# A change to a kernel

A Trainium2 kernel in raw Bass. Each change is traced through the code before it is run; then its result is given, and at the end why.

## The inputs

From the reference program:

~~~python
kernel_name = 'mk_decoder_preln_d2_seqx_r4_6f22cf'
~~~

The reference program's inputs, by name, type and shape:

~~~text
x: float32 [2, 512, 512]
ctx_2048: float32 [2, 1024, 512]
L0_attn_W_in: float32 [2048, 512]
L0_attn_conv_w: float32 [1024, 1024]
L0_attn_W_x: float32 [160, 1024]
L0_attn_W_dt: float32 [1024, 128]
L0_attn_b_dt: float32 [1024]
L0_attn_D: float32 [1024]
L0_attn_W_out: float32 [512, 1024]
L0_xattn_wq: float32 [512, 512]
L0_xattn_bq: float32 [512]
L0_xattn_wkv: float32 [1024, 512]
L0_xattn_bkv: float32 [1024]
L0_xattn_wp: float32 [512, 512]
L0_xattn_bp: float32 [512]
L0_ffn_sw1: float32 [256, 512]
L0_ffn_swg: float32 [256, 512]
L0_ffn_sw2: float32 [512, 256]
L0_ffn_rw1: float32 [16, 256, 128]
L0_ffn_rwg: float32 [16, 256, 128]
L0_ffn_rw2: float32 [16, 128, 256]
L0_ffn_Wg: float32 [16, 512]
L0_ffn_Wdown: float32 [128, 512]
L0_ffn_Wup: float32 [512, 128]
L0_ffn_biases: float32 [16]
L1_attn_qkv_w: float32 [6144, 512]
L1_attn_out_w: float32 [512, 2048]
L1_attn_gate_w: float32 [2048, 512]
L1_attn_norm_w: float32 [2048]
L1_xattn_Wq: float32 [512, 512]
L1_xattn_Wg: float32 [512, 512]
L1_xattn_bg: float32 [512]
L1_xattn_Wkv: float32 [1024, 512]
L1_xattn_Wo: float32 [512, 512]
L1_ffn_gate_w: float32 [2048, 512]
L1_ffn_up_w: float32 [2048, 512]
L1_ffn_down_w: float32 [512, 2048]
~~~

## The kernel

This version passes the check below. Parts that the changes do not touch are left out, as marked.

~~~python
import numpy as np
import concourse.bass as bass
from concourse import mybir
F32 = mybir.dt.float32
BF16 = mybir.dt.bfloat16
U32 = mybir.dt.uint32
F32R = mybir.dt.float32r
ALU = mybir.AluOpType
ACT = mybir.ActivationFunctionType
AX = mybir.AxisListType
P = 128
TOK, DM = 1024, 512
# ... lines 13 to 153 left out
def norm_and_split(c, tag, high, low):
    aggr_done, rstd_done, normed = c.sem(f"{tag}_aggr_done"), c.sem(f"{tag}_rstd_done"), c.sem(f"{tag}_normed")
    turn_and_split(c, tag, high, low, (aggr_done, rstd_done, normed))
def turn_and_split(c, tag, high, low, norm=None):
    nc = c.nc
    turned, high_done, low_done = c.sem(f"{tag}_turned"), c.sem(f"{tag}_high_done"), c.sem(f"{tag}_low_done")
    def tile_of(part, t):
        return part[:, :, t * P:(t + 1) * P]
    with nc.Block() as block:
# ... lines 163 to 167 left out
        def _(dve):
            if norm:
                layernorm_dve(c, tag, *norm)
            for t in range(TT):
                dve.wait_ge(high_done, t + 1)
                nc.vector.tensor_tensor(tile_of(low, t), c.ps[:, t, :].rearrange("p (k t) -> p k t", k=KD),
                                        tile_of(high, t).bitcast(F32), ALU.subtract).then_inc(low_done, 1)
            dve.wait_ge(low_done, TT)
# ... lines 176 to 216 left out
def mixer(c):
# ... lines 218 to 236 left out
    x_low = [c.at(f"a_x_low{n}", [P, KD, BANK], F32R, kb) for n, kb in enumerate((196, 188))]
# ... lines 238 to 242 left out
    high, low, half_set = c.sem("a_high"), c.sem("a_low"), c.sem("a_half_set")
# ... lines 244 to 285 left out
    B_SPLITS = [(in_k, start.wkT[:], [w[:] for w in start.wk_parts]),
# ... lines 287 to 289 left out
    with nc.Block() as block:
        @block.sync
        def _(sp):
# ... lines 293 to 301 left out
            sp.wait_ge(low, len(SPLITS))
# ... lines 303 to 316 left out
        def _(pe):
# ... lines 318 to 320 left out
            for q in range(FIRST):
                pe.wait_ge(low, 2 * (q + 1))
# ... lines 323 to 327 left out
            for m in range(KD):
                for k in range(KI):
                    if k % KHALF == 0:
                        pe.wait_ge(low, 2 * FIRST + 1 + k // KHALF)
# ... lines 332 to 340 left out
            for j, (n, m) in enumerate(JOBS):
# ... lines 342 to 374 left out
        def _(act):
            for loaded, src, dst in SPLITS:
                act.wait_ge(loaded, 16)
                nc.scalar.activation(dst[0], src, ACT.Copy).then_inc(high, 1)
# ... lines 379 to 395 left out
            for j, (n, m) in enumerate(JOBS):
# ... lines 397 to 412 left out
            for loaded, src, dst in B_SPLITS:
                act.wait_ge(loaded, 16)
                nc.scalar.activation(dst[0], src, ACT.Copy).then_inc(b_high, 1)
# ... lines 416 to 424 left out
        def _(dve):
            for i, (_, src, dst) in enumerate(SPLITS):
                dve.wait_ge(high, i + 1)
                nc.vector.tensor_tensor(dst[1], src, dst[0].bitcast(F32), ALU.subtract).then_inc(low, 1)
# ... lines 429 to 445 left out
            for j, (n, m) in enumerate(JOBS):
# ... lines 447 to 485 left out
                def low_start(i):
                    dve.wait_ge(b_high, i + 1)
                    _, src, dst = B_SPLITS[i]
                    nc.vector.tensor_tensor(dst[1], src, dst[0].bitcast(F32), ALU.subtract).then_inc(b_low, 1)
# ... lines 490 to 504 left out
def int8_rows(c, tag, src, ints, scale, n, start=None):
    nc, dve = c.nc, c.nc.vector
    step = c.sem(f"{tag}_step")
    inv = c.at(f"{tag}_inv", [P, n], F32, 50.5)
    nc.vector.tensor_reduce(scale[:], src[:], AX.X, ALU.max, apply_absolute_value=True).then_inc(step, 1)
    dve.wait_ge(step, 1)
    nc.vector.tensor_scalar(scale[:], scale[:], 1.0 / 127.0, 1e-8, ALU.mult, ALU.max).then_inc(step, 1)
    dve.wait_ge(step, 2)
    nc.vector.reciprocal(inv[:], scale[:]).then_inc(step, 1)
    dve.wait_ge(step, 3)
    for j in range(n):
        nc.vector.tensor_scalar(src[:, j, :], src[:, j, :], inv[:, j:j + 1], ROUND, ALU.mult, ALU.add).then_inc(step, 1)
    for j in range(n):
        dve.wait_ge(step, 4 + j)
        last = nc.vector.tensor_scalar(ints[:, j, :], src[:, j, :], -ROUND, None, ALU.add)
# ... lines 520 to 560 left out
def cross_attention(c):
# ... lines 562 to 581 left out
    kS = [c.at(f"b_kS{i}", [P, 4, KEYS], F32R, kb) for i, kb in enumerate((116, 132))]
    qS = [c.at(f"b_qS{i}", [P, 4, BANK], F32R, kb) for i, kb in enumerate((148, 168))]
# ... lines 584 to 615 left out
    SOURCES = ([(xq, xqF, t) for t in range(TT)] + [(wq_int, wqT, m) for m in range(KD)]
# ... lines 617 to 642 left out
    LEAD, TURN_AT = 6, 12
# ... lines 644 to 648 left out
    for slot in range(2 * NSS + 5):
        g, here = slot // SLOTS, len(JOBS)
        if g + 1 < NG and slot % SLOTS == (TURN_AT if g else 13):
# ... lines 652 to 666 left out
    STEPS_AT = {4 * SLOTS + at: step for at, step in
                [(4 + t, ("maxima", t)) for t in range(4)] + [(8, ("scales", 0))] + [(9 + t, ("rounded", t)) for t in range(4)]
                + [(at, ("residual", t)) for t, at in enumerate((21, 23, 25, 29))]
                + [(at, ("stats", t)) for t, at in enumerate((31, 33, 37, 39))]
# ... lines 671 to 689 left out
    def split_rows(sp, g, h):
        s_, rows = g % 2, slice(h * DH, (h + 1) * DH)
        for place, part in enumerate((0, 0, 1)):
            sp.dma_start(kS[s_][place * DH:(place + 1) * DH, h, :].bitcast(F32),
                         k_parts[rows, part, :].bitcast(F32)).then_inc(in_st[s_][h], 16)
        for place, part in enumerate((0, 1, 0)):
# ... lines 696 to 731 left out
    def split_group(pool, g, part):
# ... lines 733 to 739 left out
        src, parts = ((k, k_parts), (q, q_parts))[part % 2]
        if part < 2:
            nc.gpsimd.tensor_copy(parts[:, 0, :], src).then_inc(split_done, 1)
        else:
            pool.wait_ge(split_done, 2 + 4 * (g - 1) + part - 1)
            nc.gpsimd.tensor_tensor(parts[:, 1, :], src, parts[:, 0, :].bitcast(F32), ALU.subtract).then_inc(split_done, 1)
    QJOBS = 2 * KD
    FIRST_AT = {n: list(range(lo, hi)) for n, lo, hi in ((4, 0, 2), (5, 2, 8), (6, 8, 14), (7, 14, 17))}
    with nc.Block() as block:
# ... lines 749 to 802 left out
        def _(pe):
# ... lines 804 to 821 left out
            def turn(j):
                src, _, m = SOURCES[j]
# ... lines 824 to 831 left out
                for k in range(KD):
                    last = nc.tensor.transpose(turned_bank(j)[:, k, :], src[:, m, k * P:(k + 1) * P], c.identb[:])
# ... lines 834 to 868 left out
            for n in range(4, NC):
                units = [(keys, m) for m in range(KD)] + [(values, i) for i in range(PER)]
                jobs = list(FIRST_AT[n])
                for at, (product, i) in enumerate(units):
# ... lines 873 to 1122 left out
        def _(dve):
# ... lines 1124 to 1196 left out
            for n in range(4, NC):
                jobs = list(FIRST_AT[n])
                units = [(None, m) for m in range(KD)] + [(move_value, i) for i in range(PER)]
                for at, (move, i) in enumerate(units):
# ... lines 1201 to 1214 left out
            def rounded(t):
# ... lines 1216 to 1238 left out
            def step(kind, t):
# ... lines 1240 to 1244 left out
                elif kind == "rounded":
                    dve.wait_ge(v_ready, 16)
                    rounded(t)
# ... lines 1248 to 1290 left out
            for slot, here in enumerate(JOBS_AT):
                for j in here:
                    job(j)
                if slot in STEPS_AT:
                    step(*STEPS_AT[slot])
# ... lines 1296 to 1300 left out
            for t in range(4, TT):
                rounded(t)
# ... lines 1303 to 1320 left out
class ExpertsHead:
    E, LAT, HID, SCALE = 16, 128, 256, 2.5
    KH = HID // P
    def __init__(self, c):
        self.c = c
        E, LAT, HID, KH = self.E, self.LAT, self.HID, self.KH
# ... lines 1327 to 1350 left out
        self.w_row = [c.at(f"c_w_row{i}", [P, TOK], F32, kb) for i, kb in enumerate((52, 56))]
# ... lines 1352 to 1356 left out
        self.logit_done, self.prob_done, self.step = (c.sem(f"c_{n}") for n in ("logit_done", "prob_done", "step"))
# ... lines 1358 to 1376 left out
    def load_up(self, sp, which):
        dst, src, loaded = ((self.r1T, "c_r1T", self.in_r1), (self.rgT, "c_rgT", self.in_rg))[which]
        sp.dma_start(dst[:], self.c.dram[src].rearrange("e p n -> p e n")).then_inc(loaded, 16)
# ... lines 1380 to 1443 left out
    def high_weights(self, act, i):
        loaded, src, dst = self.splits[i]
        act.wait_ge(loaded, 16)
        self.c.nc.scalar.activation(dst[0], src, ACT.Copy).then_inc(self.r_high, 1)
# ... lines 1448 to 1465 left out
    def low_weights(self, dve, i):
        _, src, dst = self.splits[i]
        dve.wait_ge(self.r_high, i + 1)
        self.c.nc.vector.tensor_tensor(dst[1], src, dst[0].bitcast(F32), ALU.subtract).then_inc(self.r_low, 1)
    def route(self, dve):
        nc, E, step = self.c.nc, self.E, self.step
        prob, sel, rest, top, total, w = self.prob, self.sel, self.rest, self.top, self.total, self.w
        done = [0]
        def chained(ins):
            done[0] += 1
            ins.then_inc(step, 1)
            dve.wait_ge(step, done[0])
# ... lines 1478 to 1497 left out
def expert_programs(c, head):
    nc = c.nc
    E, LAT, KH = head.E, head.LAT, head.KH
    r1_parts, rg_parts, r2_parts, xl_parts = head.r1_parts, head.rg_parts, head.r2_parts, head.xl_parts
    relu, sq = head.relu, head.sq
    HR, LATE = 4, 2
    h = [c.at(f"c_h{i}", [P, BANK], F32, kb) for i, kb in enumerate((128, 130, 176, 178))]
# ... lines 1505 to 1577 left out
    def gpsimd(pool):
        for j, (e, n, m) in enumerate(UP):
# ... lines 1580 to 1583 left out
    def vector(dve):
# ... lines 1585 to 1589 left out
        for j, (e, n, m) in enumerate(UP):
# ... lines 1591 to 1608 left out
class GatedTensors:
    def __init__(self, c):
# ... lines 1611 to 1627 left out
        self.g_high = [c.at(f"e_g_high{n}", [P, KD, BANK], F32R, kb) for n, kb in enumerate((157, 181))]
# ... lines 1629 to 1729 left out
def linear_attention(c):
# ... lines 1731 to 1745 left out
    w3_parts = [take(f"w3_{part}", [P, 3, KD, P], F32R, 6) for part in ("high", "low")]
# ... lines 1747 to 1757 left out
    ga_parts = [take(f"ga_{part}", [P, SG, TOK], F32R, 8) for part in ("high", "low")]
# ... lines 1759 to 1762 left out
    FR, FSLOTS = 2, 3
# ... lines 1764 to 1780 left out
    f_step, f_scaled, f_ratio, f_rounded, f_rows = (c.sem(f"d_f_{n}") for n in ("step", "scaled", "ratio", "rounded", "rows"))
# ... lines 1782 to 1788 left out
    step, zeroed = c.sem("d_step"), c.sem("d_zeroed")
# ... lines 1790 to 1803 left out
    def pair_weights(sp, p):
        for i, name in enumerate(("d_wq", "d_wk", "d_wg")):
# ... lines 1806 to 1845 left out
    with nc.Block() as block:
# ... lines 1847 to 2070 left out
        def _(act):
            def pair(p, first=0, last=6):
                j = first_job(p)
                for i in range(first, last):
# ... lines 2075 to 2077 left out
                    src = c.ps[:, (j + i) % 2, :]
# ... lines 2079 to 2085 left out
                    if i < 4:
                        dst = (qF, kF)[part][:, tok]
                        nc.scalar.activation(dst, src, ACT.Silu).then_inc(proj_moved, 1)
                    else:
                        nc.scalar.activation(ga[:, p % 2, tok], src, ACT.Sigmoid).then_inc(proj_moved, 1)
# ... lines 2091 to 2158 left out
            for i, (loaded, count, raw, parts) in enumerate(c_splits):
# ... lines 2160 to 2191 left out
        def _(dve):
            nc.vector.memset(S[:], 0.0).then_inc(step, 1)
            nc.vector.memset(ones[:], 1.0)
            dve.wait_ge(step, 1)
            dve.wait_ge(in_c, 48)
            steps = [1]
            f_steps = [0]
            def weight_scales(u):
                src = fw[:, u % FSLOTS, :]
# ... lines 2201 to 2203 left out
                mx_scales(c, f_step, f_steps, f_scaled, src, fscale[:], finv[:], FR)
                for i in range(FR):
                    rows, factor = mx_parts(src, FR)[i], mx_parts(finv[:], FR)[i]
                    dve.wait_ge(f_scaled, FR * u + i + 1)
                    mx_times(nc.vector, rows, factor).then_inc(f_ratio, 1)
            def weight_round(u):
                src = fw[:, u % FSLOTS, :]
# ... lines 2211 to 2213 left out
                mx_round(c, f_step, f_steps, f_rounded, src, faux[:], FR)
                for i in range(FR):
                    rows, factor = mx_parts(src, FR)[i], mx_parts(fscale[:], FR)[i]
# ... lines 2217 to 2242 left out
            def states(p):
# ... lines 2244 to 2246 left out
                for ch in range(CH - 1):
                    for hh in range(2):
# ... lines 2249 to 2255 left out
                        if hh == 0:
                            last.then_inc(step, 1)
                            steps[0] += 1
                    last.then_inc(s_ready, 1)
                    dve.wait_ge(step, steps[0])
# ... lines 2261 to 2322 left out
            low_values(0)
            for i in range(3):
                low_weights(1, i)
            round_weights(2 * UNITS_FIRST - 2)
            for p in range(PAIRS):
                mask_products(p, 0)
                decay_keys(p)
                if p % SG == 0 and p > 0:
                    low_outputs(p // SG - 1)
                if 1 <= p < PAIRS - 1:
                    for b in range(2):
                        low_gated(p - 1, b)
                mask_products(p, 1)
                if p % SG == 0 and p > 0:
                    add_outputs(p // SG - 1)
                if 1 <= p < PAIRS - 1:
                    round_weights(2 if p in (PAIRS - 4, PAIRS - 3) else 1)
                low_weights(p + 2, 0)
                states(p)
                if p == PAIRS - 1:
                    for b in range(2):
                        low_gated(p - 1, b)
                    low_outputs(SUMS - 1)
                low_weights(p + 2, 1)
                if p % GP == GP - 1 and p + 1 < PAIRS:
                    low_values(p // GP + 1)
                if p + 2 < PAIRS:
                    round_weights(1)
                low_weights(p + 2, 2)
                for b in range(2):
                    gate(p, b)
                    if p == PAIRS - 1:
                        low_gated(p, b)
                if p % GP == GP - 1 and p + 1 < PAIRS:
                    round_weights(2 * UNITS_GROUP)
            add_last()
            keys_vector(dve)
FP8_ROUND = 1.5 * 2.0 ** 20
FP8_SMALL = 2.0 ** -6
def mx_parts(ap, n):
    size = ap.shape[-1] // n
    return [ap[:, i * size:(i + 1) * size] for i in range(n)]
def mx_scales(c, step, steps, scaled, src, scale, inv, n):
    dve = vector = c.nc.vector
    srcs, scales, invs = mx_parts(src, n), mx_parts(scale, n), mx_parts(inv, n)
    first = steps[0]
    for i in range(n):
        vector.tensor_reduce(scales[i], srcs[i].rearrange("p (b m) -> p b m", m=MX), AX.X, ALU.max,
                             apply_absolute_value=True).then_inc(step, 1)
    for i in range(n):
        dve.wait_ge(step, first + i + 1)
        vector.tensor_scalar(scales[i], scales[i], 1.0 / 448.0, 1e-30, ALU.mult, ALU.max).then_inc(step, 1)
    for i in range(n):
# ... lines 2376 to 2382 stand in the diff
    for i in range(n):
        vector.tensor_scalar(auxs[i].bitcast(U32), srcs[i].bitcast(U32), 0x7F800000, None, ALU.bitwise_and).then_inc(step, 1)
# ... lines 2385 to 2390 stand in the diff
    for i in range(n):
        dve.wait_ge(step, first + 2 * n + i + 1)
        vector.tensor_tensor(srcs[i], srcs[i], auxs[i], ALU.subtract).then_inc(rounded, 1)
    steps[0] += 3 * n
def mx_times(engine, src, scale):
    blocks = src.rearrange("p (b m) -> p b m", m=MX)
    return engine.tensor_tensor(blocks, blocks, scale.unsqueeze(2).to_broadcast(list(blocks.shape)), ALU.mult)
def mx_feed_forward(c):
    nc = c.nc
    INTER = 2048
    NCH, UNIT = INTER // BANK, 2 * DM
    STEPS, LAG, HR, XU = NCH * TT, TT, TT, TT // 2
    def parts(name, shape, kb, size):
        return [c.at(f"f_{name}_high", shape, F32R, kb), c.at(f"f_{name}_low", shape, F32R, kb + size)]
    gT = parts("gT", [P, 2, KD, BANK], 52, 16)
    uT = parts("uT", [P, 2, KD, BANK], 84, 16)
    dT = parts("dT", [P, 2, KD, DM], 116, 16)
    raw = [c.at(f"f_{name}_turned", [P, 2, KD, BANK], F32, kb) for name, kb in (("gT", 68), ("uT", 100), ("dT", 132))]
    scale = c.at("f_scale", [P, 4, UNIT // MX], F32, 148)
    inv = c.at("f_inv", [P, 4, UNIT // MX], F32, 148.5)
    w = c.at("f_w", [P, 2, KD * DM], F32, 149)
    xF = [c.at("f_x_high", [P, KD, TOK], F32R, 16), c.at("f_x_low", [P, KD, TOK], F32R, 165)]
    h = c.at("f_h", [P, HR, BANK], F32, 181)
    silu = c.at("f_silu", [P, 2, BANK], F32, 197)
    aux = c.at("f_aux", [P, UNIT], F32, 201)
    aux_first = c.at("f_aux_first", [P, UNIT], F32, 92)
    shift = c.at("f_shift", [P, TT], F32, 50.75)
    hF = parts("hF", [P, 2, KD, P], 32, 4)
# ... lines 2419 to 2425 stand in the diff
        first = KD * j + 2 * (t % 2)
        return [first, first + 1] if n > 0 and 3 * n + 2 <= j < len(FJOBS) else []
    SCALED_AT = {4: [0], 5: [1], 6: [2]} | {2 * u + 1: [u] for u in range(3, STEPS // 2)}
    ROUNDED_AT = {2 * u + 6: [u] for u in range(STEPS // 2 - 3)} | {STEPS - 2 + i: [STEPS // 2 - 4 + i] for i in range(1, 4)}
    def h_turns(s):
        if s < LAG:
            return []
# ... lines 2433 to 2444 stand in the diff
    in_w = [c.sem(f"f_in_w{i}") for i in range(2)]
    step, scaled, ratio, rounded, quantised = (c.sem(f"f_{n}") for n in ("step", "scaled", "ratio", "rounded", "quantised"))
    turned, high_done, low_done = c.sem("f_turned"), c.sem("f_high_done"), c.sem("f_low_done")
    g_done, u_done, silu_done, h_done, out_done, added = (c.sem(f"f_{n}") for n in (
        "g_done", "u_done", "silu_done", "h_done", "out_done", "added"))
    norm = TileNorm(c, "f")
    e = c.gated
    ST, W = e.ST, e.W
    in_wo = c.sem("e_in_wo")
    kv_done, kv_ready = c.sem("e_kv_done"), c.sem("e_kv_ready")
    q_done, q_exp, q_min, q_ready = (c.sem(f"e_{n}") for n in ("q_done", "q_exp", "q_min", "q_ready"))
    gate_done, gate_ready = c.sem("e_gate_done"), c.sem("e_gate_ready")
    den_done, z_shifted, z_ready, z_high, z_low, spread_done, gz_done, num_done, ag_done = (
        c.sem(f"e_{n}") for n in ("den_done", "z_shifted", "z_ready", "z_high", "z_low", "spread_done", "gz_done", "num_done",
                                  "ag_done"))
    in_heads, in_headsT, headsT_ready = c.sem("e_in_heads"), c.sem("e_in_headsT"), c.sem("e_headsT_ready")
    e_out_done, e_added = c.sem("e_out_done"), c.sem("e_added")
    wo_high, wo_low, g_high, g_low, g_low_pool, shifted = (c.sem(f"e_{n}") for n in (
        "wo_high", "wo_low", "g_high", "g_low", "g_low_pool", "shifted"))
    BY_POOL = (4, 5)
    w_high, w_low = c.sem("e_w_high"), c.sem("e_w_low")
    ex_turned, ex_high, ex_low = c.sem("e_x_turned"), c.sem("e_x_high"), c.sem("e_x_low")
    SPLITS = [(e.wqT, e.wq_parts), (e.wgT, e.wg_parts)]
    JOBS = [(n, m) for n in range(2) for m in range(KD)]
    NJ = len(JOBS)
    def tokens(n):
        return slice(n * BANK, (n + 1) * BANK)
    def unit_rows(u):
        if u < XU:
            return xn[:, u * UNIT:(u + 1) * UNIT]
        t = 2 * (u - XU) % HR
        return h[:, t:t + 2, :].rearrange("p t n -> p (t n)")
    def turn_rows(e):
        if e[0] == "w":
            return w[:, e[1] // KD % 2, e[1] % KD * DM:(e[1] % KD + 1) * DM]
        return c.xn[:, e[1], :] if e[0] == "x" else h[:, e[1] % HR, :]
    def turn_parts(e):
        if e[0] == "x":
            return [p_[:, :, e[1] * P:(e[1] + 1) * P] for p_ in xF]
        if e[0] == "w":
            return weight_parts(e[1])
        return [p_[:, e[1] % 2, :, :] for p_ in hF]
    def weight_parts(i):
        name, n = FJOBS[i // KD]
        into = {"f_g": gT, "f_u": uT, "f_d": dT}[name]
        return [p_[:, n % 2, :, i % KD * P:(i % KD + 1) * P] for p_ in into]
    def w_count(i):
        return i if i < W_FIRST else i - (W_SECOND - W_FIRST)
    def turned_weights(i):
        name, n = FJOBS[i // KD]
        return raw[("f_g", "f_u", "f_d").index(name)][:, n % 2, :, i % KD * P:(i % KD + 1) * P]
    def turn_bank(e):
        return c.ps[:, TURN_AT[e] % 2, :].rearrange("p (k o) -> p k o", k=KD)
# ... lines 2498 to 2506 left out
    with nc.Block() as block:
        @block.sync
        def _(sp):
# ... lines 2510 to 2513 left out
            for j in range(len(FJOBS)):
                if 4 <= j < 7:
                    sp.wait_ge(turned, TURN_AT[("w", KD * (j - 1) - 1)] + 1)
# ... lines 2517 to 2521 left out
            for t in range(TT):
                sp.wait_ge(added, STEPS - TT + t + 1)
# ... lines 2524 to 2526 left out
        def _(pool):
            def ratios(u):
                pool.wait_ge(scaled, 2 * (u + 1))
                mx_times(nc.gpsimd, unit_rows(u), inv[:, u % 4, :]).then_inc(ratio, 1)
            def products(u):
                pool.wait_ge(rounded, 2 * (u + 1))
                mx_times(nc.gpsimd, unit_rows(u), scale[:, u % 4, :]).then_inc(quantised, 1)
            def lows(units):
                for i in units:
                    pool.wait_ge(w_high_done, w_count(i) + 1)
                    high_, low_ = weight_parts(i)
                    nc.gpsimd.tensor_tensor(low_, turned_weights(i), high_.bitcast(F32), ALU.subtract).then_inc(w_low_done, 1)
            pool.wait_ge(wo_high, 1)
            for k in range(KD):
                nc.gpsimd.tensor_tensor(e.wo_parts[1][:, k, :], e.woT[:, k, :], e.wo_parts[0][:, k, :].bitcast(F32),
                                        ALU.subtract).then_inc(wo_low, 1)
            for t in range(2):
                norm.root_pool(pool, t)
            for j in BY_POOL:
                pool.wait_ge(g_high, j + 1)
                high_, low_, gated_ = gated_parts(j)
                nc.gpsimd.tensor_tensor(low_, gated_, high_.bitcast(F32), ALU.subtract).then_inc(g_low_pool, 1)
            for t in range(2, TT):
                norm.root_pool(pool, t)
                pool.wait_ge(norm.rstd_done, t + 1)
                nc.gpsimd.tensor_scalar(shift[:, t:t + 1], c.mv[:, t, 0:1], c.rstd[:, t:t + 1], -1.0, ALU.mult, ALU.mult).then_inc(shifted, 1)
            for s in range(STEPS + LAG):
                for u in ROUNDED_AT.get(s, []):
                    products(XU + u)
                lows(w_turns(s) if s < STEPS else [])
                for u in SCALED_AT.get(s, []):
                    ratios(XU + u)
        @block.vector
        def _(dve):
            steps = [0]
            def low(e):
                i, (high, low_) = TURN_AT[e], turn_parts(e)
                dve.wait_ge(high_done, i + 1)
                nc.vector.tensor_tensor(low_, turn_bank(e), high.bitcast(F32), ALU.subtract).then_inc(low_done, 1)
            def turn_weights(units):
                for i in units:
                    name, n = FJOBS[i // KD]
                    if i % KD == 0:
                        dve.wait_ge(in_w[i // KD % 2], 16 * (i // KD // 2 + 1))
                        if name == "f_d" and n >= 2:
                            dve.wait_ge(out_done, TT * (n - 1))
                        elif n >= 2:
                            dve.wait_ge(g_done, TT * (n - 1))
                            dve.wait_ge(u_done, TT * (n - 1))
                    nc.vector.transpose(turned_weights(i).rearrange("p k (c o) -> p c k o", o=MX),
                                        w[:, i // KD % 2, i % KD * DM:(i % KD + 1) * DM]
                                        .rearrange("p (c k i) -> p c k i", k=KD, i=MX)).then_inc(w_turned, 1)
            def unit_scales(u):
                if u >= XU:
                    dve.wait_ge(h_done, 2 * (u - XU) + 2)
                else:
                    dve.wait_ge(norm.normed, 2 * u + 2)
                if u >= 4:
                    dve.wait_ge(quantised, u - 3)
                mx_scales(c, step, steps, scaled, unit_rows(u), scale[:, u % 4, :], inv[:, u % 4, :], 2)
# ... lines 2587 to 2597 stand in the diff
            def inverse(b):
                dve.wait_ge(den_done, b + 1)
                nc.vector.tensor_scalar(e.z[:, b, :], c.ps[0:16, b, :], 1e-6, None, ALU.add).then_inc(z_shifted, 1)
                dve.wait_ge(z_shifted, b + 1)
                nc.vector.reciprocal(e.z[:, b, :], e.z[:, b, :]).then_inc(z_ready, 1)
            def low_inverse(b):
                dve.wait_ge(z_high, b + 1)
                nc.vector.tensor_tensor(e.z_parts[1][:, b, :], e.z[:, b, :], e.z_parts[0][:, b, :].bitcast(F32),
                                        ALU.subtract).then_inc(z_low, 1)
            def gate_over_z(j):
                b, m = JOBS[j]
                dve.wait_ge(gate_ready, j + 1)
                dve.wait_ge(spread_done, j + 1)
                if j >= 2:
                    dve.wait_ge(ag_done, j - 1)
                nc.vector.tensor_tensor(e.gz[:, j % 2, :], c.ps[:, j % 2, :], e.gF[:, m, tokens(b)], ALU.mult).then_inc(gz_done, 1)
            def low_turned(i):
                high_, low_ = weight_parts(i)
                dve.wait_ge(w_high_done, w_count(i) + 1)
                nc.vector.tensor_tensor(low_, turned_weights(i), high_.bitcast(F32), ALU.subtract).then_inc(w_low_done, 1)
            def gated(j):
                b, m = JOBS[j]
                dve.wait_ge(gz_done, j + 1)
                dve.wait_ge(num_done, j + 1)
                nc.vector.tensor_tensor(e.gF[:, m, tokens(b)], c.ps[:, 2 + j % 2, :], e.gz[:, j % 2, :], ALU.mult).then_inc(ag_done, 1)
            def add_gated(t):
                dve.wait_ge(e_out_done, t + 1)
                nc.vector.tensor_tensor(c.x[:, t, :], e_out_bank(t), c.x[:, t, :], ALU.add).then_inc(e_added, 1)
            def measure(t):
                dve.wait_ge(e_added, t + 1)
                norm.measure_dve(dve, t)
            def low_gated(j):
                dve.wait_ge(g_high, j + 1)
                high_, low_, gated_ = gated_parts(j)
                nc.vector.tensor_tensor(low_, gated_, high_.bitcast(F32), ALU.subtract).then_inc(g_low, 1)
            def low_weights(i):
                raw, parts_ = SPLITS[i]
                dve.wait_ge(w_high, i + 1)
                nc.vector.tensor_tensor(parts_[1][:], raw[:], parts_[0][:].bitcast(F32), ALU.subtract).then_inc(w_low, 1)
            low_weights(0)
            for b in range(2):
                for t in range(4 * b, 4 * b + 4):
                    dve.wait_ge(ex_high, t + 1)
                    nc.vector.tensor_tensor(e_tile(e.x_parts[1], t), e_bank(t), e_tile(e.x_parts[0], t).bitcast(F32),
                                            ALU.subtract).then_inc(ex_low, 1)
                dve.wait_ge(kv_done, b + 1)
                dve.wait_ge(in_heads, 16)
                for m in range(KD):
                    col = m % 2 * W
                    nc.vector.tensor_tensor(e.kv[:, b, m, :], c.ps[:, 2 * b + m // 2, col:col + P], e.blocks[:],
                                            ALU.mult).then_inc(kv_ready, 1)
                    nc.vector.tensor_scalar(e.ksum[:, b, m, :], e.heads[:, m, :], c.ps[:, 2 * b + m // 2, col + P:col + W],
                                            None, ALU.mult).then_inc(kv_ready, 1)
            low_weights(1)
            for j, (n, m) in enumerate(JOBS):
                dve.wait_ge(q_exp, j + 1)
                nc.vector.scalar_tensor_tensor(e.qF[:, m, tokens(n)], c.ps[:, 4 + j % 2, :], 0.0, e.ex[:, j % 2, :],
                                               ALU.max, ALU.add).then_inc(q_ready, 1)
                if j == 4:
                    inverse(0)
                elif j == 5:
                    low_inverse(0)
            for i in range(NJ // 2):
                units = range(KD * i, KD * (i + 1)) if i < 2 else []
                turn_weights(units)
                if i == 0:
                    inverse(1)
                    low_inverse(1)
                elif i == 3:
                    for t in range(2):
                        add_gated(t)
                        measure(t)
                    for t in range(2):
                        norm.scale_by_blocks(dve, t)
                    unit_scales(0)
                for j in (2 * i, 2 * i + 1):
                    gate_over_z(j)
                for j in (2 * i, 2 * i + 1):
                    gated(j)
                for u in units:
                    low_turned(u)
                if i == 1:
                    for j in range(KD):
                        low_gated(j)
            for j in range(KD, NJ):
                if j not in BY_POOL:
                    low_gated(j)
            for t in (2, 3):
                add_gated(t)
                measure(t)
            unit_round(0)
            add_gated(4)
            measure(4)
            unit_scales(1)
            add_gated(5)
            measure(5)
            for t in (6, 7):
                add_gated(t)
            unit_round(1)
            for t in (6, 7):
                measure(t)
            for s in range(STEPS + LAG):
                if s in (2, 4):
# ... lines 2701 to 2710 stand in the diff
                    dve.wait_ge(u_done, s + 1)
                    if s >= HR:
                        dve.wait_ge(turned, TURN_AT[("h", s - HR)] + 1)
                    nc.vector.tensor_tensor(by_blocks(h[:, s % HR, :]), in_order(c.ps[:, 4 + s % 2, :]),
                                            in_order(silu[:, s % 2, :]), ALU.mult).then_inc(h_done, 1)
                    if s == 0:
                        unit_scales(2)
                    for u in SCALED_AT.get(s, []):
                        unit_scales(XU + u)
                if s >= LAG:
                    d = s - LAG
                    dve.wait_ge(out_done, d + 1)
                    if d >= TT:
                        dve.wait_ge(added, d - TT + 1)
                    nc.vector.tensor_tensor(c.x[:, d % TT, :], c.ps[:, 6 + d % 2, :], c.x[:, d % TT, :], ALU.add).then_inc(added, 1)
        @block.tensor
        def _(pe):
            def turn(e):
                i = TURN_AT[e]
                if e[0] == "w":
                    pe.wait_ge(in_w[e[1] // KD % 2], 16 * (e[1] // KD // 2 + 1))
                else:
                    pe.wait_ge(quantised, (0 if e[0] == "x" else XU) + e[1] // 2 + 1)
                if i >= 2:
                    pe.wait_ge(low_done, i - 1)
                for k in range(KD):
                    last = nc.tensor.matmul(c.ps[:, i % 2, k * P:(k + 1) * P], turn_rows(e)[:, k * P:(k + 1) * P], c.ident[:],
                                            start=k == 0, stop=k == KD - 1, is_transpose=True)
                last.then_inc(turned, 1)
            def take_high(e):
                pe.wait_ge(negated, 1)
                pe.wait_ge(high_done, TURN_AT[e] + 1)
                nc.tensor.matmul(turn_bank(e), neg_ident[:], turn_parts(e)[0], start=False, stop=True,
                                 skip_group_check=True).then_inc(lowered, 1)
            def up(s, bank, wT, freed, done, units):
                n, t = s // TT, s % TT
# ... lines 2747 to 2752 stand in the diff
                        for r in units:
                            take_high(r)
                    last = product_of_parts(nc, c.ps[:, bank, :], [x[:, k, t * P:(t + 1) * P] for x in xF],
                                            [p_[:, n % 2, k, :] for p_ in wT], k == 0, k == KD - 1)
                last.then_inc(done, 1)
            def turn_token_rows(t):
                if t >= 4:
                    pe.wait_ge(ex_low, t - 3)
                for k in range(KD):
                    last = nc.tensor.transpose(c.ps[:, 4 + t % 4, k * P:(k + 1) * P], c.xn[:, t, k * P:(k + 1) * P], c.ident[:])
                last.then_inc(ex_turned, 1)
            def denominators(b):
                pe.wait_ge(q_ready, KD * (b + 1))
                for m in range(KD):
                    last = nc.tensor.matmul(c.ps[0:16, b, :], e.ksum[:, b, m, :], e.qF[:, m, tokens(b)],
                                            start=m == 0, stop=m == KD - 1)
                last.then_inc(den_done, 1)
            def spread_inverse(j):
                b, m = JOBS[j]
                pe.wait_ge(z_low, b + 1)
                if j >= 2:
                    pe.wait_ge(gz_done, j - 1)
                for part in range(2):
                    last = nc.tensor.matmul(c.ps[:, j % 2, :], e.headsT[:, m, :], e.z_parts[part][:, b, :],
                                            start=part == 0, stop=part == 1)
                last.then_inc(spread_done, 1)
            def numerator(j):
                b, m = JOBS[j]
                if j >= 2:
                    pe.wait_ge(ag_done, j - 1)
                nc.tensor.matmul(c.ps[:, 2 + j % 2, :], e.kv[:, b, m, :], e.qF[:, m, tokens(b)],
                                 start=True, stop=True).then_inc(num_done, 1)
            for b in range(2):
                for m in range(KD):
                    turn_token_rows(KD * b + m)
                    for s in range(ST // 2):
                        t = b * ST // 2 + s
                        last = nc.tensor.matmul(c.ps[:, 2 * b + m // 2, m % 2 * W:(m % 2 + 1) * W],
                                                e.kf[:, t, m * P:(m + 1) * P], e.v[:, t, m, :],
                                                start=s == 0, stop=s == ST // 2 - 1)
                last.then_inc(kv_done, 1)
            for j, (n, m) in enumerate(JOBS):
                if j >= 2:
                    pe.wait_ge(q_ready, j - 1)
                pe.wait_ge(w_low, 1)
                pe.wait_ge(ex_low, TT)
                for k in range(KD):
                    last = product_of_parts(nc, c.ps[:, 4 + j % 2, :], [w_[:, k, m * P:(m + 1) * P] for w_ in e.wq_parts],
                                            [x[:, k, tokens(n)] for x in e.x_parts], k == 0, k == KD - 1)
                last.then_inc(q_done, 1)
                if j == 4:
                    pe.wait_ge(kv_ready, 2 * NJ)
                    denominators(0)
# ... lines 2806 to 2835 left out
                    denominators(1)
                gate(2 * i + 1)
                if i == 0:
                    pe.wait_ge(headsT_ready, 1)
                    pe.wait_ge(z_shifted, 2)
                for j in (2 * i, 2 * i + 1):
                    spread_inverse(j)
                for j in (2 * i, 2 * i + 1):
                    numerator(j)
                if i == 2:
                    pe.wait_ge(q_ready, NJ)
                    pe.wait_ge(in_wo, 16)
                if i >= 2:
                    for t in (2 * i - 4, 2 * i - 3):
                        project(t)
            pe.wait_ge(gate_ready, NJ)
            for t in range(4, TT):
                project(t)
            pe.wait_ge(ag_done, NJ)
            for s in range(STEPS + LAG):
                for r in h_turns(s):
                    turn(r)
                if s < STEPS:
                    n, t = s // TT, s % TT
                    pe.wait_ge(low_done, TURN_AT[("x", t)] + 1)
                    if n == 1:
                        pe.wait_ge(low_done, TURN_AT[("w", W_SECOND - 1)] + 1)
                    else:
                        pe.wait_ge(w_low_done, w_count(KD * (3 * n + 2) - 1) + 1)
                    up(s, 2 + s % 2, gT, silu_done, g_done, TURNED_AT.get(2 * s, []))
                    if s < 2:
                        pe.wait_ge(e_added, TT - 1 + s)
                    up(s, 4 + s % 2, uT, h_done, u_done, TURNED_AT.get(2 * s + 1, []))
                if s >= LAG:
                    d = s - LAG
                    if d // TT == 0:
                        pe.wait_ge(low_done, TURN_AT[("w", 3 * KD - 1)] + 1)
                    else:
                        pe.wait_ge(w_low_done, w_count(KD * (3 * (d // TT) + 3) - 1) + 1)
                    pe.wait_ge(low_done, TURN_AT[("h", d)] + 1)
                    if d == 0:
                        pe.wait_ge(e_added, TT)
                    if d >= 2:
                        pe.wait_ge(added, d - 1)
                    for k in range(KD):
                        last = product_of_parts(nc, c.ps[:, 6 + d % 2, :], [p_[:, d % 2, k, :] for p_ in hF],
                                                [p_[:, d // TT % 2, k, :] for p_ in dT], k == 0, k == KD - 1)
                    last.then_inc(out_done, 1)
        @block.scalar
        def _(act):
            def high(e):
                act.wait_ge(turned, TURN_AT[e] + 1)
                if e[0] == "h" and e[1] >= 2:
# ... lines 2889 to 2895 stand in the diff
                nc.scalar.activation(weight_parts(i)[0], turned_weights(i), ACT.Copy).then_inc(w_high_done, 1)
            def high_weights(i):
                raw, parts_ = SPLITS[i]
                nc.scalar.activation(parts_[0][:], raw[:], ACT.Copy).then_inc(w_high, 1)
            def high_inverse(b):
                act.wait_ge(z_ready, b + 1)
                nc.scalar.activation(e.z_parts[0][:, b, :], e.z[:, b, :], ACT.Copy).then_inc(z_high, 1)
            high_weights(0)
            nc.scalar.activation(neg_ident[:], c.ident[:], ACT.Copy, scale=-1.0).then_inc(negated, 1)
            for t in range(TT):
                act.wait_ge(ex_turned, t + 1)
                nc.scalar.activation(e_tile(e.x_parts[0], t), e_bank(t), ACT.Copy).then_inc(ex_high, 1)
            high_weights(1)
            for j in range(NJ):
                act.wait_ge(q_done, j + 1)
                if j >= 2:
                    act.wait_ge(q_ready, j - 1)
                nc.scalar.activation(e.ex[:, j % 2, :], c.ps[:, 4 + j % 2, :], ACT.Relu, scale=-1.0).then_inc(q_min, 1)
                act.wait_ge(q_min, j + 1)
                nc.scalar.activation(e.ex[:, j % 2, :], e.ex[:, j % 2, :], ACT.Exp, scale=-1.0).then_inc(q_exp, 1)
                if j == 5:
                    high_inverse(0)
                    act.wait_ge(in_headsT, 16)
                    nc.scalar.activation(e.headsT[:], e.headsT_raw[:], ACT.Copy).then_inc(headsT_ready, 1)
            def high_gated(j):
                high_, _, gated_ = gated_parts(j)
                act.wait_ge(ag_done, j + 1)
                nc.scalar.activation(high_, gated_, ACT.Copy).then_inc(g_high, 1)
            def scale(t):
                act.wait_ge(shifted, t - 1)
                nc.scalar.activation(by_blocks(c.xn[:, t, :]), in_order(c.x[:, t, :]), ACT.Identity, bias=shift[:, t:t + 1],
                                     scale=c.rstd[:, t:t + 1]).then_inc(norm.normed, 1)
            act.wait_ge(in_wo, 16)
            nc.scalar.activation(e.wo_parts[0][:], e.woT[:], ACT.Copy).then_inc(wo_high, 1)
            for j, (n, m) in enumerate(JOBS):
                act.wait_ge(gate_done, j + 1)
                nc.scalar.activation(e.gF[:, m, tokens(n)], c.ps[:, 6 + j % 2, :], ACT.Sigmoid,
                                     bias=e.bg[:, m:m + 1]).then_inc(gate_ready, 1)
                if j == 1:
                    high_inverse(1)
                if j in (1, 3):
                    for i in range(2 * j - 2, 2 * j + 2):
                        high_turned(i)
                if j == 3:
                    for i in range(KD):
                        high_gated(i)
            for j in range(KD, NJ):
                high_gated(j)
            def split(units):
                for r in units:
                    high(r)
                for r in units:
                    low(r)
# ... lines 2949 to 2952 left out
            for s in range(STEPS + LAG):
                split(TURNED_AT.get(2 * s, []))
                for r in h_turns(s):
                    high(r)
                if s < STEPS:
# ... lines 2958 to 2965 left out
                split(TURNED_AT.get(2 * s + 1, []))
# ... lines 2967 to 3036 left out
~~~

## The check

Each version is built for the chip and then run in the instruction-level simulator with its race detector on. The run must end, and the outputs must be finite and agree with the reference within bounds. A version can fail by a data race, a semaphore race, a deadlock, NaN or inf, wrong values, a read of memory that it has not written, or a refusal by the build. The simulator fills memory that was never written with NaN and refuses most reads of bytes that still belong to an earlier tile.

## Change 1, to the kernel above

~~~diff
--- before.py
+++ after.py
@@ -2376,7 +2376,7 @@
         dve.wait_ge(step, first + n + i + 1)
         vector.reciprocal(invs[i], scales[i]).then_inc(scaled, 1)
     steps[0] += 2 * n
-def mx_round(c, step, steps, rounded, src, aux, n):
+def mx_round(c, step, steps, rounded, src, aux, n, between=None):
     dve = vector = c.nc.vector
     srcs, auxs = mx_parts(src, n), mx_parts(aux, n)
     first = steps[0]
@@ -2385,6 +2385,8 @@
     for i in range(n):
         dve.wait_ge(step, first + i + 1)
         vector.tensor_scalar(auxs[i], auxs[i], FP8_SMALL, FP8_ROUND, ALU.max, ALU.mult).then_inc(step, 1)
+    if between is not None:
+        between()
     for i in range(n):
         dve.wait_ge(step, first + n + i + 1)
         vector.tensor_tensor(srcs[i], srcs[i], auxs[i], ALU.add).then_inc(step, 1)
@@ -2419,7 +2421,8 @@
     xn = c.xn[:].rearrange("p t n -> p (t n)")
     W_FIRST, W_SECOND = 2 * KD, 5 * KD
     TURNED_AT = ({hs: [("w", W_FIRST + 2 * i), ("w", W_FIRST + 2 * i + 1)] for i, hs in enumerate((0, 1, 2, 4, 8, 9))}
-                 | {4 * i + 3: [("x", 2 * i + 2), ("x", 2 * i + 3)] for i in range(3)})
+                 | {4 * i + 3: [("x", 2 * i + 2), ("x", 2 * i + 3)] for i in range(3)}
+                 | {2 * STEPS - 1: [("h", STEPS - LAG)]})
     def w_turns(s):
         n, t = s // TT, s % TT
         j = 3 * n + 1 + t // 2
@@ -2433,12 +2436,13 @@
         if s < STEPS:
             return [("h", s - LAG)]
         ahead = s - LAG + 1
-        return ([("h", ahead - 1)] if s == STEPS else []) + ([("h", ahead)] if ahead < STEPS else [])
+        return [("h", ahead)] if ahead < STEPS else []
     FIRST = [("x", 0), ("x", 1)]
     TURNS = list(FIRST)
     for s in range(STEPS + LAG):
-        TURNS += TURNED_AT.get(2 * s, []) + TURNED_AT.get(2 * s + 1, []) + h_turns(s)
+        TURNS += h_turns(s) + TURNED_AT.get(2 * s, []) + TURNED_AT.get(2 * s + 1, [])
     TURN_AT = {e: i for i, e in enumerate(TURNS)}
+    LOWERED_AT = {e: i for i, e in enumerate(e for e in TURNS if e[0] != "h" or e[1] == STEPS - LAG)}
     neg_ident = c.at("f_neg_ident", [P, P], F32R, 205.5)
     negated, lowered = c.sem("f_negated"), c.sem("f_lowered")
     w_turned, w_high_done, w_low_done = (c.sem(f"f_{n}") for n in ("w_turned", "w_high_done", "w_low_done"))
@@ -2587,11 +2591,11 @@
                 if u < XU:
                     dve.wait_ge(scaled, 2 * (u + 1))
                     mx_times(nc.vector, unit_rows(u), inv[:, u % 4, :]).then_inc(ratio, 1)
-            def unit_round(u):
+            def unit_round(u, between=None):
                 dve.wait_ge(ratio, u + 1)
                 if u >= 1:
                     dve.wait_ge(rounded, 2 * u)
-                mx_round(c, step, steps, rounded, unit_rows(u), (aux_first if u == 0 else aux)[:], 2)
+                mx_round(c, step, steps, rounded, unit_rows(u), (aux_first if u == 0 else aux)[:], 2, between)
                 if u < XU:
                     dve.wait_ge(rounded, 2 * (u + 1))
                     mx_times(nc.vector, unit_rows(u), scale[:, u % 4, :]).then_inc(quantised, 1)
@@ -2701,10 +2705,13 @@
                     unit_round(1 + s // 2)
                 if s == 2:
                     unit_scales(3)
-                for r in h_turns(s):
+                for r in h_turns(s) if s != STEPS + 2 else []:
                     low(r)
                 for u in ROUNDED_AT.get(s, []):
-                    unit_round(XU + u)
+                    if s == STEPS + 1:
+                        unit_round(XU + u, lambda: low(h_turns(STEPS + 2)[0]))
+                    else:
+                        unit_round(XU + u)
                 turn_weights(w_turns(s) if s < STEPS else [])
                 if s < STEPS:
                     dve.wait_ge(silu_done, s + 1)
@@ -2747,6 +2754,8 @@
                 if s >= 2:
                     pe.wait_ge(freed, s - 1)
                 for r in units:
+                    if r[0] == "h":
+                        pe.wait_ge(low_done, TURN_AT[r])
                     turn(r)
                 for k in range(KD):
                     if k == 2:
@@ -2889,7 +2898,7 @@
                     act.wait_ge(out_done, e[1] - 1)
                 nc.scalar.activation(turn_parts(e)[0], turn_bank(e), ACT.Copy).then_inc(high_done, 1)
             def low(e):
-                act.wait_ge(lowered, TURN_AT[e] + 1)
+                act.wait_ge(lowered, LOWERED_AT[e] + 1)
                 nc.scalar.activation(turn_parts(e)[1], turn_bank(e), ACT.Copy).then_inc(low_done, 1)
             def high_turned(i):
                 act.wait_ge(w_turned, w_count(i) + 1)
~~~

### Trace

1. The hunks in order.
   - `mx_round` gains `between`, called after the second loop. It touches no semaphore itself.
   - `TURNED_AT` gains key 63 with `("h", 24)`, since STEPS=32 and LAG=8.
   - `h_turns(32)` drops h24 and keeps h25.
   - `TURNS` now puts `h_turns(s)` first. `LOWERED_AT` is new.
   - `unit_round` passes `between` on.
   - The DVE loop skips its low at s=34. At s=33 it gives `low(h_turns(34)[0])` to `unit_round`.
   - `up` waits `low_done` before an h turn.
   - The scalar `low` waits `lowered` by `LOWERED_AT`.

2. Numbering. x0,x1 take 0,1. s=0 gives w8..w11 at 2..5, and s=1 gives w12,w13,x2,x3 at 6..9. s=2 gives 10,11, s=3 gives x4,x5 at 12,13, s=4 gives 14..17, and s=5 gives x6,x7 at 18,19. h0 is 20 at s=8, so hk is 20+k. Both lists are non-empty only at s=31: h23=43, then h24=44, and h25=45 at s=32. No other index moves, so waits such as `TURN_AT[("w", W_SECOND - 1)] + 1` keep their values. `LOWERED_AT` holds 0..19 unchanged and h24=20.

3. Do the three queues visit h23, h24, h25 in that order? PE at s=31 runs `turn(h23)`, `up` with gT (key 62, empty), then `up` with uT (key 63, h24). Scalar runs `high(h23)`, then its silu part (partly left out), then `split(TURNED_AT.get(2 * s + 1, []))`. DVE runs `low(h23)` only. At s=32 all take h25. `turned` and `high_done` reach 44, 45, 46 in step with the indices.

4. Is h24 ready to turn at s=31? PE waits `quantised` ≥ 4+12+1 = 17, which is unit XU+12. `ROUNDED_AT` maps 2u+6 to u for u=0..12, so that unit is rounded at DVE s=30 and multiplied by the pool at its s=30. Its ratios came at s=25 (`2 * u + 1`). DVE s=30 needs `u_done` 31 and `out_done` 23, both from PE s=30. Nothing here needs PE s=31, so no cycle forms.

5. Added wait `pe.wait_ge(low_done, TURN_AT[r])` is `low_done` ≥ 44. The 44th increment is DVE `low(h23)`, at the head of DVE s=31, which needs `high_done` 44. Scalar `high(h23)` needs `turned` 44, issued by PE before `up`, and `out_done` 22, from PE s=29. It is satisfiable. It also places DVE's 44th increment before the scalar engine's 45th.

6. Can PE, scalar and DVE block one another inside `up(31, 5, ...)`? `freed` is `h_done` ≥ 30, met. `take_high(h24)` at k=2 waits `high_done` 45. Scalar `high(h24)` waits `turned` 45, posted before the products, and `out_done` 23, posted by d=22 at PE s=30. The silu ahead of it needs `g_done` 32, posted by the preceding `up`. Scalar `low(h24)` waits `lowered` 21: twenty w/x increments plus this one. DVE waits `u_done` 32 for its product, after `low(h23)` and `unit_round(XU + 13)`, whose ratios date from s=27. The chain runs PE, scalar, PE, scalar with no return through DVE.

7. PSUM. h24 has index 44, hence bank 0. Its last reader is DVE `low(h22)`, counted by 43. `take_high` adds with `start=False`. Between it and the transposes PE writes only bank 5, so no `first_mm` clears bank 0's bits, and the Trainium skill states that an fp32 transpose does set them. High is subtracted through `neg_ident` over a [128,4,128] view, 512 columns, one bank, as for w and x. `turn(h25)` uses bank 1 (`low_done` ≥ 44, h23 gone), while the scalar engine may still read bank 0. `turn(h26)` returns to bank 0 after `low_done` ≥ 45.

8. Is `neg_ident` intact so much later? It occupies 205.5 to 206 KB. `aux` ends at 205, silu at 201, h at 197, and hF lies at 32 to 40. No printed tensor of the main loop overlaps it. It is written once under `negated`, which `take_high` waits for.

9. hF slots. h24 writes slot 0, high and low. The last reader is d=22 and `high` waited for its `out_done` 23; `low` follows on the same queue. PE's d=23 meanwhile reads slot 1. h25 into slot 1 waits `out_done` 24 (d=23). h26 into slot 0 waits `out_done` 25 (d=24).

10. Can `low_done` 45 be met by the wrong increment? PE at d=24 waits 45 and reads slot 0. The candidates are scalar `low(h24)` and DVE `low(h25)`, and PE does not wait 45 before `turn(h25)`. DVE `low(h25)` waits `high_done` 46, posted by scalar `high(h25)`, issued after scalar `low(h24)`. The skill's PSUM page calls the ScalarE queue strict FIFO and says attached increments fire at completion. So 46 on `high_done` follows the increment of `low(h24)`. This ordering rests on one engine's FIFO rather than on a wait; no counter-schedule appears from the printed lines.

11. The DVE change at s=33. `low(h26)` runs, then `unit_round(19, ...)`, inside which `low(h27)` waits `high_done` 48. Scalar `high(h27)` needs `turned` 48 and `out_done` 26. PE must finish d=25 at s=33: `low_done` 46 (`low(h25)`, DVE s=32) and `added` 24 (d=23, DVE s=31). Both precede. `turn(h27)` needs `quantised` 18, the pool's s=31 work, and `low_done` 46. All are available without the rest of `unit_round(19)`, so DVE is released. At s=34 the skip prevents a second `low(h27)`.

12. Does the inserted instruction disturb the rounding? `low` posts only `low_done`, so `step` counts `first + n + i + 1` stay right. It writes hF low slot 1, free by `out_done` 26, and reads bank 1. `unit_round(19)` touches h slots 6,7 and `aux`. Those rows are turned only at s=37 and 38, behind `quantised` 20.

13. Tail. PE d=26 at s=34 waits `low_done` 48 and `added` 25; the latter came at DVE s=32. DVE then adds d=25 after the round, and s=35 onward runs as numbered. `h_turns(39)` is empty and the last h31 has index 51.

14. Weighing. Every wait closes with exact counts, and no cycle or overwritten slot was found. The riskiest new access is the scalar engine's low of h24 between two DVE lows on `low_done`. It is closed in front by `pe.wait_ge(low_done, TURN_AT[r])` and behind by the queue order of scalar `low(h24)` and `high(h25)`. The forecast is a pass, the remaining doubt being how the detector treats that second order.

Verdict before the run: it passes the check (chance of passing: 85 in 100).

### Result

The version passed the check.

## Why change 1 passed

A near version deadlocked:

~~~text
DeadlockException: Deadlock detected!
simulate(): machine quiescent with 9 timeline(s) still parked — deadlock:
  Core 0: ACT is stuck at I-19593 (Activation, kernel.py:2901): f_lowered (Sem102) is 21 and must be >= 45. Everything found on this core that adds to it has run; PE I-18978 (Matmult, kernel.py:2749) is the last in program order.
  Core 0: DVE is stuck at I-16842 (TensorTensor, kernel.py:2568): f_high_done (Sem114) is 45 and must be >= 46. ACT I-19596 (Activation, kernel.py:2898) would add 1, but comes 2 instructions after I-19593, where ACT is stuck; 6 more instructions would add to it.
[cut]
~~~

From that version to this one:

~~~diff
--- before.py
+++ after.py
@@ -2443,4 +2443,5 @@
         TURNS += h_turns(s) + TURNED_AT.get(2 * s, []) + TURNED_AT.get(2 * s + 1, [])
     TURN_AT = {e: i for i, e in enumerate(TURNS)}
+    LOWERED_AT = {e: i for i, e in enumerate(e for e in TURNS if e[0] != "h" or e[1] == STEPS - LAG)}
     neg_ident = c.at("f_neg_ident", [P, P], F32R, 205.5)
     negated, lowered = c.sem("f_negated"), c.sem("f_lowered")
@@ -2898,5 +2899,5 @@
                 nc.scalar.activation(turn_parts(e)[0], turn_bank(e), ACT.Copy).then_inc(high_done, 1)
             def low(e):
-                act.wait_ge(lowered, TURN_AT[e] + 1)
+                act.wait_ge(lowered, LOWERED_AT[e] + 1)
                 nc.scalar.activation(turn_parts(e)[1], turn_bank(e), ACT.Copy).then_inc(low_done, 1)
             def high_turned(i):
~~~

The riskiest place is the scalar engine's `low` for h24. Change 1 adds `("h", 24)` to `TURNED_AT`, so an h turn goes through `take_high` and scalar `low`. Only `take_high` increments `lowered`. The other h turns use DVE's `low` and never touch it.

In `TURNS`, 20 w and x turns come first, then h0 to h23, so `TURN_AT[("h", 24)]` is 44. At that point `lowered` can reach only 20 + 1 = 21. `LOWERED_AT` leaves out every h turn except h24, giving index 20. The wait `LOWERED_AT[e] + 1` is then 21, met exactly by h24's own `take_high`. For w and x turns both tables agree at 0 to 19.

The near version kept `TURN_AT[e] + 1`, which is 45. Its message shows this: ACT holds at `f_lowered`, which is 21 and must be >= 45, and everything found that adds to it has run. DVE then waits for `f_high_done` 46, the high of h25, which ACT would issue two instructions later.

The deciding rule comes from the code and the message: a wait must count the increments its semaphore really gets. On `low_done`, `pe.wait_ge(low_done, TURN_AT[r])` puts DVE's 44th increment before ACT's 45th. DVE's 46th follows through `high_done` 46, issued by ACT after its `low`.

On a chip. No chip run of this version is shown, and a pass in the simulator leaves that open.

The trace in hindsight. The forecast was right. Step 6, with the numbering of step 2, decided it: scalar `low(h24)` waits `lowered` 21, "twenty w/x increments plus this one", the value in the near version's message.

Step 13 is false where it says "PE d=26 at s=34 waits `low_done` 48": `TURN_AT[("h", 26)]` is 46, so the wait is 47.

The doubt in steps 10 and 14, how the detector treats ACT's increment between two DVE increments, is settled for this checker by the pass. Step 3 named the left-out silu part.

To carry over. When one more item is sent through a path with its own semaphore, count that semaphore's increments over the items that take the path. An index over all items fits only while the skipped ones come later.
